# Graph network layer: edge messages summed per destination, then node update

A Trainium2 kernel in raw Bass, and a series of changes to it. Each change is traced through the code, then its result is given.

Edges are handled in pairs of 512-edge groups, and a software pipeline of `BODY = 4` steps per turn runs on the tensor, scalar and vector engines with fixed lags between its stages. The sync queue stores the node table to DRAM, loads edge features and weights into two alternating slots, and fetches one of the eight tiles of every pair in `FETCHED` row by row into `fetched`. From the fifth pair on, `gpsimd` gathers the remaining table rows into `gathered`, a ring of four pairs. The vector engine adds these rows to the edge products in PSUM, the scalar engine applies the relu, and the tensor engine multiplies by one-hot windows to sum per destination node. `pre_ready` frees a place of the ring, while `gather_in`, `gather_few` and `rows_in` announce that its rows have landed.

## The inputs

The reference program's inputs, by name, type and shape:

~~~text
x: float32 [6250, 128]
src: int32 [106250]
dst: int32 [106250]
edge_attr_64: float32 [106250, 64]
edge_weight: float32 [106250]
L0_gnn_We1: float32 [64, 128]
L0_gnn_be1: float32 [128]
L0_gnn_We2: float32 [128, 128]
L0_gnn_be2: float32 [128]
L0_gnn_Wt: float32 [1, 128]
L0_gnn_bt: float32 [128]
L0_gnn_Wn1: float32 [256, 128]
L0_gnn_bn1: float32 [128]
L0_gnn_Wn2: float32 [128, 128]
L0_gnn_bn2: float32 [128]
~~~

## The kernel

This version passes the check below. Parts that the changes do not touch are left out, as marked.

~~~python
from contextlib import ExitStack
import concourse.bass as bass
from concourse import mybir
ALU = mybir.AluOpType
ACT = mybir.ActivationFunctionType
AX_X = mybir.AxisListType.X
F32 = mybir.dt.float32
BF16 = mybir.dt.bfloat16
I32 = mybir.dt.int32
DVE_ENGINE = mybir.EngineType.DVE
PE_ENGINE = mybir.EngineType.PE
SP_ENGINE = mybir.EngineType.SP
ACT_ENGINE = mybir.EngineType.Activation
P = 128
TILES = 4
GE = TILES * P
SG = 4
SE = SG * GE
W = 64
EPS = 1e-5
NEWTON = 3
NEWTON_START = 0x5f375a86
RSTD_STEPS = 3 + 3 * NEWTON
BT = 4
XCH = 2
RING = 4
PAIR = 2
PE2 = PAIR * GE
EF_LAG, MSG_LAG, H_LAG, SUM_LAG, ADD_LAG, SUPER_LAG = 1, 2, 3, 3, 4, 6
RAW, RAW_BEFORE = 8, 4
FETCH_SUPERS = 6
ORDER = [0, 2, 1, 3]
SRC_AT, DST_AT = 7, 15
def gnn_kernel(nc, x, src, dst, edge_attr, edge_weight, We1, be1, We2, be2, Wt, bt, Wn1, bn1, Wn2, bn2, out):
    N, C = x.shape
    E, F = edge_attr.shape
    SUPERS = 1 + E // SE
    G = SUPERS * SG
    SHARED = SUPERS * SE - E
    PAIRS = G // PAIR
    BODY = 4
    SLOTS = PAIR * BODY
    TURNS = SUPERS // 2
    SPAN_TABLES = 4
    SUFFIX_STEPS = next(n for n in range(16) if 1 << n >= SUPERS)
    STEPS = PAIRS + SUPER_LAG - 1
    PERIOD, FIRST = FETCH_SUPERS // 2, 2
    assert (TURNS - FIRST) % PERIOD == 0
    FETCHED = [2 * (m + FETCH_SUPERS) for m in range(2, SUPERS - FETCH_SUPERS + 1, FETCH_SUPERS)]
    ROWS = [P, G - P]
    BN = BT * P
    FULL = N // BN
    LAST = N - FULL * BN
    BLOCKS = [(P, BT)] * FULL + [(LAST, 1)]
    CHUNKS = FULL // XCH
    JOBS = BLOCKS + [(P, BT)] * RAW_BEFORE
    ZERO = -(-(N + W) // len(BLOCKS))
    assert C == P and F == 64 and E % SE and SUPERS % 2 == 0 and P < G <= 2 * P
    assert FULL % XCH == 0 and 0 < LAST <= P and 0 < SHARED <= GE
    assert TILES * C == BT * C and BT * C == BN and RAW == 2 * SG == SLOTS and RAW_BEFORE == SG
    table = nc.dram_tensor("node_table", (N, C), F32).ap()
    spans_dram = nc.dram_tensor("spans_dram", (G, 2), I32).ap()
    with ExitStack() as ctx:
        def sb(name, shape, dt=F32):
            return ctx.enter_context(nc.sbuf_tensor(name, shape, dt))
        def psum(name, shape):
            return ctx.enter_context(nc.psum_tensor(name, shape, F32))
        def sem(name):
            return ctx.enter_context(nc.semaphore(name))
# ... lines 70 to 77 left out
        bn2_all = sb("bn2_all", [P, C])
        x_sb = sb("x_sb", [P, len(BLOCKS), BT * C])
        staged_own = sb("staged_own", [P, 3, BT * C])
        raw_own = sb("raw_own", [P, RAW - RAW_BEFORE, GE])
        acc = sb("acc", [P, 2, N + W])
        sums, counts = acc[:, 0, :], acc[:, 1, :]
        zero_c = sb("zero_c", [P, 1])
        src_rows = sb("src_rows", [P, 2, GE], I32)
        dst_rows = sb("dst_rows", [P, 2, GE], I32)
        span_f = sb("span_f", [P, 2, 2])
        span_i = sb("span_i", [P, 2, 2], I32)
        src_e = sb("src_e", [P, G, TILES], I32)
        raw_e = sb("raw_e", [P, RAW, TILES], I32)
        dst_e = sb("dst_e", [P, G, TILES])
        dst_more = sb("dst_more", [P, TILES])
        fetched = sb("fetched", [P, 2, C])
        spans = sb("spans", [1, G, 2], I32)
        widths = sb("widths", [1, G])
        widest = sb("widest", [1, SUPERS], I32)
        widest_all = sb("widest_all", [1, 1], I32)
        least_from = sb("least_from", [1, 2, 2 * SUPERS])
        lowest = sb("lowest", [1, SUPERS], I32)
        ea = [sb(f"ea{i}", [P, SG, TILES * F]) for i in range(2)]
        ew = [sb(f"ew{i}", [P, SG, GE]) for i in range(2)]
        eaT = sb("eaT", [P, 2, PAIR * 2 * P])
        h1 = sb("h1", [P, 2, PE2])
        tw = sb("tw", [P, 2, PE2])
        efw = sb("efw", [P, 2, PE2])
        gathered = sb("gathered", [P, SLOTS, GE])
        h = sb("h", [P, SLOTS, GE])
        onehot = sb("onehot", [P, 2, PAIR * TILES, W])
# ... lines 109 to 133 left out
        raw_xT = onehot[:, 1, :, :].rearrange("p t w -> p (t w)")
        wn1_in, weights_in, late_in, src_in, dst_in = (
            sem(n) for n in ("wn1_in", "weights_in", "late_in", "src_in", "dst_in"))
        x_in = [sem(f"x_in{i}") for i in range(CHUNKS + 1)]
        table_out = [sem(f"table_out{i}") for i in range(3)]
        span_out, spans_in = sem("span_out"), sem("spans_in")
        ea_in = [sem(f"ea_in{i}") for i in range(2)]
        ew_in = [sem(f"ew_in{i}") for i in range(2)]
        raw_e_in = [sem(f"raw_e_in{i}") for i in range(3)]
        raw_in = [sem(f"raw_in{i}") for i in range(RAW)]
        gather_in = [sem(f"gather_in{i}") for i in range(BODY)]
        last_gather_in = [sem(f"last_gather_in{i}") for i in range(1 + TILES)]
        y_out, rows_in, gather_few = (sem(n) for n in ("y_out", "rows_in", "gather_few"))
        fetched_in = [sem(f"fetched_in{i}") for i in range(2)]
        ident_ready, zero_ready, window_ids_ready, tables_zero = (
            sem(n) for n in ("ident_ready", "zero_ready", "window_ids_ready", "tables_zero"))
        xT_ps, xT_ready, table_ps, table_ready = (sem(n) for n in ("xT_ps", "xT_ready", "table_ps", "table_ready"))
        raw_xT_ps, raw_xT_ready, raw_ps, raw_ready = (
            sem(n) for n in ("raw_xT_ps", "raw_xT_ready", "raw_ps", "raw_ready"))
        src_cast, dst_cast, dst_moved = sem("src_cast"), sem("dst_cast"), sem("dst_moved")
        dst_shifted = sem("dst_shifted")
        src_ps, dst_ps, src_e_ready, dst_e_ready = (
            sem(n) for n in ("src_ps", "dst_ps", "src_e_ready", "dst_e_ready"))
        span_found, span_ready, spans_ready = (sem(n) for n in ("span_found", "span_ready", "spans_ready"))
        eaT_ps, eaT_ready, h1_ps, h1_ready, tw_ready = (
            sem(n) for n in ("eaT_ps", "eaT_ready", "h1_ps", "h1_ready", "tw_ready"))
        ef_ps, efw_ready, msg_ps, pre_ready, h_ready = (
            sem(n) for n in ("ef_ps", "efw_ready", "msg_ps", "pre_ready", "h_ready"))
        onehot_ready, hits_ready, last_counted = (sem(n) for n in ("onehot_ready", "hits_ready", "last_counted"))
        sum_ps, sums_ready, acc_added, y_copied = (
            sem(n) for n in ("sum_ps", "sums_ready", "acc_added", "y_copied"))
        last_pre, last_h = sem("last_pre"), sem("last_h")
        more_first, more_onehot, more_moved, more_hits, more_counted, more_sum, more_added = (
            sem(n) for n in ("more_first", "more_onehot", "more_moved", "more_hits", "more_counted", "more_sum",
                             "more_added"))
        staged, lowest_step, mean_var_ready = sem("staged"), sem("lowest_step"), sem("mean_var_ready")
# ... lines 170 to 183 left out
        def tiled(a):
            return a.rearrange("p (t c) -> p t c", c=C)
# ... lines 186 to 191 left out
        def by_block(a):
            return a[0:FULL * BN].rearrange("(b p t) c -> p b (t c)", p=P, t=BT), a[FULL * BN:N]
        x_blocks, x_last = by_block(x)
        out_blocks, out_last = by_block(out)
        table_blocks, table_last = by_block(table)
        def wait(eng, semaphore, value):
            if not (isinstance(value, int) and value <= 0):
                eng.wait_ge(semaphore, value)
        def wait_table(eng):
            for r, n in enumerate((RING, RING, len(BLOCKS) - 2 * RING)):
                eng.wait_ge(table_out[r], 16 * n)
        def live(i, k, lag):
            return not isinstance(i, int) or 0 <= i * BODY + k - lag < PAIRS
        def upto(n):
            return min(n, PAIRS) if isinstance(n, int) else n
        def super_at(i, k):
            return i * 2 + (k - SUPER_LAG) // 2
        def super_live(i, k):
            return k % 2 == 0 and (not isinstance(i, int) or 0 <= super_at(i, k) < SUPERS)
        def super_place(k):
            return (k - SUPER_LAG) * PAIR % SLOTS
        checked, period = {}, {}
        def straight_line(eng, step, finish):
            for s in range(STEPS):
                if s == BODY:
                    eng.wait_ge(spans_ready, SPAN_TABLES)
                    eng.nop(nofuse=True)
                step(s // BODY, s % BODY)
                finish(s // BODY, s % BODY)
        def main_loop(eng, engine, step, finish, end, held):
            checked[engine] = False
            for k in range(BODY):
                step(0, k)
            before = dict(held)
            eng.wait_ge(spans_ready, SPAN_TABLES)
            eng.nop(nofuse=True)
            most = nc.values_load(widest_all[0:1, 0:1], engines=(engine,), min_val=0, max_val=N - 1)
            with eng.If(most < W):
                for s in range(BODY, STEPS):
                    step(s // BODY, s % BODY)
                    finish(s // BODY, s % BODY)
                eng.nop(nofuse=True)
                end()
            with eng.Else():
                checked[engine] = True
                held.clear()
                held.update(before)
                for k in range(BODY):
                    step(1, k)
                    finish(1, k)
                held.clear()
                with eng.Fori(0, (TURNS - FIRST) // PERIOD) as n:
                    for c in range(PERIOD):
                        period[engine] = n, c
                        for k in range(BODY):
                            step(n * PERIOD + (FIRST + c), k)
                            finish(n * PERIOD + (FIRST + c), k)
                held.clear()
                for s in range(PAIRS, STEPS):
                    step(s // BODY, s % BODY)
                    finish(s // BODY, s % BODY)
                eng.nop(nofuse=True)
                end()
        STAGE, TILE, Y, SCALE, ROWS_AT = 0, 1, 3, 0, 1
        def count_blocks(eng, name):
            blocks = eng.alloc_register(name)
            eng.reg_mov(blocks, 0)
            return blocks
        def lowest_of(engine, i):
            return nc.values_load(lowest[0:1, bass.ds(i * 2 - 2, 1)], engines=(engine,), min_val=0, max_val=N - 1)
        def finish_one(eng, blocks, low, work, last):
            b = eng.snap(blocks, min_val=0, max_val=FULL)
            with eng.If(low - b * BN >= BN):
                work(eng.snap(blocks, min_val=0, max_val=FULL - 1))
                if last:
                    eng.reg_add(blocks, blocks, 1)
        def widest_of(engine, m):
            return nc.values_load(widest[0:1, bass.ds(m, 1)], engines=(engine,), min_val=0, max_val=N - 1)
        def span_of(engine, g):
            return (nc.values_load(spans[0:1, bass.ds(g, 1), 0], engines=(engine,), min_val=0, max_val=N - 1),
                    nc.values_load(spans[0:1, bass.ds(g, 1), 1], engines=(engine,), min_val=0, max_val=N - 1))
        def least_of(engine, g):
            return nc.values_load_multi_w_load_instructions(
                spans[0:1, bass.ds(g, PAIR), 0], engines=(engine,), min_val=0, max_val=N - 1,
                skip_runtime_bounds_check_because="the least of the group's nodes, which the inputs bound")[1]
# ... lines 277 to 288 left out
        N_WEIGHTS = len(loads_act) + len(loads_sp)
        @block.sync
        def _(sp):
            def load_x(c):
                sp.dma_start(x_sb[:, c * XCH:(c + 1) * XCH, :],
                             x_blocks[:, c * XCH:(c + 1) * XCH, :]).then_inc(x_in[c], 16)
            def load_rows(tile, a, landed):
                last, first, second = by_group(a)
                for to, of in ((tile[0:SG, 0, :], last), (tile[SG:P, 0, :], first), (tile[0:ROWS[1], 1, :], second)):
                    sp.dma_start(to, of).then_inc(landed, 16)
            def load_edges(slot, start):
                sp.dma_start(ea[slot][:, :, :],
                             edge_attr[bass.ds(start, SE), :].rearrange("(g p j) f -> p g (j f)", p=P, j=TILES))\
                    .then_inc(ea_in[slot], 16)
            def load_weights_of(slot, start):
                sp.dma_start(ew[slot][:, :, :].rearrange("p g e -> p (g e)"),
                             edge_weight[bass.ds(start, SE)].rearrange("(a e) -> a e", a=1).to_broadcast([P, SE]))\
                    .then_inc(ew_in[slot], 16)
# ... lines 307 to 311 left out
            for c in range(CHUNKS):
# ... lines 313 to 315 left out
                if c == 3:
                    load_raw_e(2, 4, 8)
                    load_rows(src_rows, src, src_in)
            sp.dma_start(x_sb[0:LAST, FULL, 0:C], x_last).then_inc(x_in[CHUNKS], 16)
            load_rows(dst_rows, dst, dst_in)
            for to, of in loads_sp:
                sp.dma_start(to, of).then_inc(weights_in, 16)
            for b, (rows, n) in enumerate(BLOCKS):
                sp.wait_ge(table_ready, b + 1)
                sp.dma_start(table_blocks[:, b, :] if b < FULL else table_last,
                             table_sb[b][0:rows, 0:n * C]).then_inc(table_out[min(b // RING, 2)], 16)
                if b == RING:
                    load_edges(0, E - SE)
            load_weights_of(0, E - SE)
            sp.wait_ge(span_ready, 2)
            for r in range(2):
                sp.dma_start(spans_dram[r * P:r * P + ROWS[r], :], span_i[0:ROWS[r], r, :]).then_inc(span_out, 16)
            load_edges(1, 0)
            sp.wait_ge(span_out, 32)
            sp.dma_start(spans[:, :, :], spans_dram.rearrange("(a g) k -> a g k", a=1)).then_inc(spans_in, 16)
            for to, of in loads_late:
                sp.dma_start(to, of).then_inc(late_in, 16)
            load_weights_of(1, 0)
            def fetch_rows(n, part, parts):
                g = FETCHED[n] * PAIR + PAIR - 1
                rows = src_rows[g % P:g % P + 1, g // P, :].rearrange("a (p j) -> a p j", j=TILES)
                at = [q * P // parts for q in (part, part + 1)]
                if part == 0 and n > 1:
                    sp.wait_ge(pre_ready, FETCHED[n - 2] + 1)
                _, picked = nc.values_load_multi_w_load_instructions(
                    rows[:, at[0]:at[1], ORDER[TILES - 1]], engines=(SP_ENGINE,), min_val=0, max_val=N - 1,
                    skip_runtime_bounds_check_because="the sources of the group's edges, which the inputs bound")
                for p, row in enumerate(picked, at[0]):
                    sp.dma_start(fetched[p:p + 1, n % 2, :], table[bass.ds(row, 1), :]).then_inc(fetched_in[n % 2], 16)
            def hand_over(n):
                p = FETCHED[n]
                sp.wait_ge(fetched_in[n % 2], 16 * P * (n // 2 + 1))
                sp.wait_ge(pre_ready, p - (BODY - 1))
                sp.dma_start(gathered[:, p % BODY * PAIR + PAIR - 1, (TILES - 1) * C:TILES * C], fetched[:, n % 2, :])\
                    .then_inc(rows_in, 16)
            wait_table(sp)
            for m in range(2, SUPERS):
                n, part = (m - 2) // FETCH_SUPERS, (m - 2) % FETCH_SUPERS
                sp.wait_ge(eaT_ps, (m - 1) * 2)
                load_edges(m % 2, (m - 1) * SE)
                if part == 1 and n > 0:
                    hand_over(n - 1)
                if n < len(FETCHED):
                    fetch_rows(n, 2 * part, 2 * FETCH_SUPERS)
                sp.wait_ge(tw_ready, (m - 1) * 2)
                load_weights_of(m % 2, (m - 1) * SE)
                if n < len(FETCHED):
                    fetch_rows(n, 2 * part + 1, 2 * FETCH_SUPERS)
            if (SUPERS - 2) // FETCH_SUPERS * FETCH_SUPERS == SUPERS - 2:
                hand_over(len(FETCHED) - 1)
            sp.wait_ge(last.y_done, 1)
            sp.dma_start(out_last, x_sb[0:LAST, FULL, 0:C]).then_inc(y_out, 16)
        @block.gpsimd
        def _(pool):
            pool.memset(ident[:, :], 0.0).then_inc(ident_ready, 1)
            pool.wait_ge(ident_ready, 1)
            pool.affine_select(out=ident[:, :], in_=ident[:, :], compare_op=ALU.not_equal, fill=1.0,
                               base=0, pattern=[[-1, P]], channel_multiplier=1).then_inc(ident_ready, 1)
            pool.iota(window_ids[:, :], pattern=[[1, W]], base=0, channel_multiplier=0,
                      allow_small_or_imprecise_dtypes=True).then_inc(window_ids_ready, 1)
            pool.memset(zero_c[:, :], 0.0).then_inc(zero_ready, 1)
            def gather_rows(to, rows, index, landed):
                pool.indirect_dma_start(to, None, rows, bass.IndirectOffsetOnAxis(index, 0)).then_inc(landed, 16)
            for g in range(RAW):
                if g % 2 == 0 and g <= SG:
                    pool.wait_ge(raw_e_in[g // 2], 16)
                for t in range(TILES):
                    gather_rows(raw_rows[g][:, t * C:(t + 1) * C], x, raw_e[:, g, ORDER[t]:ORDER[t] + 1], raw_in[g])
            pool.wait_ge(src_e_ready, 2)
            wait_table(pool)
            for p in range(RAW // PAIR, PAIRS):
                if p >= RAW // PAIR + BODY:
                    pool.wait_ge(pre_ready, p - (BODY - 1))
                    pool.nop(nofuse=True)
                for q in range(PAIR):
                    for t in range(TILES):
                        if p < PAIRS - 1:
                            landed = gather_few if p in FETCHED else gather_in[p % BODY]
                        else:
                            landed = last_gather_in[0 if q == 0 else 1 + t]
                        if not (p in FETCHED and (q, t) == (PAIR - 1, TILES - 1)):
                            gather_rows(gathered[:, p % BODY * PAIR + q, t * C:(t + 1) * C], table,
                                        src_e[:, p * PAIR + q, t:t + 1], landed)
        @block.scalar
        def _(act):
            for to, of in loads_first:
                act.dma_start(to, of).then_inc(wn1_in, 16)
            for to, of in loads_act:
                act.dma_start(to, of).then_inc(weights_in, 16)
            act.wait_ge(zero_ready, 1)
            nc.scalar.activation(shift[:, 0:1], zero_c[:, :], ACT.Sigmoid).then_inc(full.y_done, 1)
            def zero_counts(b):
                at = slice(b * ZERO, min(N + W, (b + 1) * ZERO))
                nc.scalar.activation(counts[:, at], zero_c[:, :].to_broadcast([P, at.stop - at.start]), ACT.Copy)\
                    .then_inc(tables_zero, 1)
            for b, (rows, n) in enumerate(JOBS):
                act.wait_ge(xT_ps, b + 1)
                wait(act, table_ps, b - (RING - 1))
                nc.scalar.activation(xT[:, b % RING, 0:n, 0:rows],
                                     xT_banks[b % 2].rearrange("p (t n) -> p t n", t=BT)[:, 0:n, 0:rows],
                                     ACT.Copy).then_inc(xT_ready, 1)
                if b < len(BLOCKS):
                    zero_counts(b)
            for b in range(2):
# ... lines 425 to 438 left out
            def relu(at):
                return nc.scalar.activation(at, at, ACT.Relu)
# ... lines 441 to 446 left out
            def copy_raw(n):
                act.wait_ge(raw_xT_ps, n + 1)
                nc.scalar.activation(raw_xT, raw_bank, ACT.Copy).then_inc(raw_xT_ready, 1)
            def step(i, k):
                s = i * BODY + k
                if live(i, k, ADD_LAG):
                    copy_sums(s - ADD_LAG, k - ADD_LAG)
                if TILE < k <= TILE + BT // 2 and 1 <= i < TURNS:
                    if k == TILE + 1:
                        low["now"] = lowest_of(ACT_ENGINE, i)
                    finish_one(act, blocks, low["now"], lambda b: copy_tiles((k - TILE - 1) * 2), False)
                if live(i, k, H_LAG):
                    g = s - H_LAG
                    at = g % BODY * PAIR
                    if g < PAIRS - 1:
                        act.wait_ge(pre_ready, g + 1)
                        relu(h[:, at:at + PAIR, :].rearrange("p q e -> p (q e)")).then_inc(h_ready, 1)
                    else:
                        relu_last(at)
                if live(i, k, 0):
                    act.wait_ge(eaT_ps, s + 1)
                    nc.scalar.activation(eaT[:, k % 2, :], psT[:, :], ACT.Copy).then_inc(eaT_ready, 1)
                if s < RAW - RAW_BEFORE - 1:
                    copy_raw(s)
                if s == 0:
                    act.wait_ge(table_out[0], 16 * RING)
                    relu_h1(s)
                    act.wait_ge(table_out[1], 16 * RING)
                if live(i, k, 0):
                    if s % 2 == 0:
                        act.wait_ge(ew_in[s // 2 % 2], s // BODY * 16 + 16)
                    wait(act, efw_ready, s - 1)
                    nc.scalar.activation(
                        tw[:, s % 2, :].rearrange("c (o i m) -> c o i m", o=2, i=2),
                        ew[s // 2 % 2][:, s % 2 * PAIR:(s % 2 + 1) * PAIR, :]
                        .rearrange("c q (p i o) -> c o i (q p)", i=2, o=2),
                        ACT.Sigmoid, bias=bt_c[:, :], scale=wt_c[:, :]).then_inc(tw_ready, 1)
                    if s:
                        relu_h1(s)
                if s == RAW - RAW_BEFORE - 2:
                    copy_raw(s + 1)
# ... lines 488 to 491 left out
            def copy_tiles(t):
                nc.scalar.activation(y_rows[:, t:t + 2, :].rearrange("p t c -> p (t c)"), y_ps, ACT.Copy)\
                    .then_inc(y_copied, 1)
# ... lines 495 to 501 left out
            def make_block(b):
                make_rows(full, b, range(BT))
                store_block(b)
            def store_block(b):
                act.wait_ge(full.y_done, b * BT + (BT + full.free))
                act.dma_start(out_blocks[:, bass.ds(b, 1), :], x_sb[:, bass.ds(b, 1), :]).then_inc(y_out, 16)
            def finish(i, k):
                if k == ROWS_AT and 2 <= i <= TURNS:
                    finish_one(act, blocks, low["now"], make_block, True)
# ... lines 511 to 513 left out
            with act.If(b < FULL):
# ... lines 515 to 517 left out
                with act.If(b < FULL - 1):
                    with act.Fori(b + 1, FULL) as b:
                        make_block(b)
            act.wait_ge(y_out, 16 * (FULL + 1))
        @block.tensor
        def _(pe):
# ... lines 524 to 529 left out
            def transpose_x(b):
                rows, n = JOBS[b]
                if b >= len(BLOCKS):
                    pe.wait_ge(raw_in[b - len(BLOCKS)], 16 * TILES)
                elif b % XCH == 0:
                    pe.wait_ge(x_in[b // XCH], 16)
# ... lines 536 to 594 left out
            def multiply_tile(rows, room, at, bank):
                nc.tensor.matmul(bank, room.sums[:, at], wn2[:, :], start=True, stop=False)
                return nc.tensor.matmul(bank, room.counts[:, at], bn2_all[:, :], start=False, stop=True)
# ... lines 598 to 605 left out
            def add_up(to, k, q, t):
                return nc.tensor.matmul(to, h[:, (k - SUM_LAG) % BODY * PAIR + q, t * C:(t + 1) * C],
                                        onehot[:, (k - SUM_LAG) % 2, q * TILES + t, :],
                                        start=(t == 0), stop=(t == TILES - 1))
            def step(i, k):
                s = i * BODY + k
                if checked[PE_ENGINE] and super_live(i, k):
                    more_windows(super_at(i, k), s, k, widest_of(PE_ENGINE, super_at(i, k)))
                raw = isinstance(i, int) and i == 0
                if k == TILE and not (isinstance(i, int) and not 1 <= i < TURNS):
                    low["now"] = lowest_of(PE_ENGINE, i)
                if raw and k == 3:
                    raw_product(3)
                    pe.wait_ge(late_in, 32)
                if live(i, k, 0):
                    wait(pe, eaT_ready, s)
                    if k % 2 == 0:
                        pe.wait_ge(ea_in[k // 2], i * 16 + 16)
                    for q in range(PAIR):
                        for a in range(2):
                            mm = nc.tensor.transpose(psT[:, (a * PAIR + q) * P:(a * PAIR + q + 1) * P],
                                                     ea[k // 2][:, k % 2 * PAIR + q, a * P:(a + 1) * P], ident[:, :])
                    mm.then_inc(eaT_ps, 1)
                if raw and k < 3:
                    raw_transposes(k)
                if not (raw and k == SUM_LAG):
                    sums_step(i, k, s)
                if live(i, k, MSG_LAG):
                    g = s - MSG_LAG
                    pe.wait_ge(efw_ready, g + 1)
                    for q in range(PAIR):
                        for t in range(TILES):
                            of = slice((t * PAIR + q) * P, (t * PAIR + q + 1) * P)
                            mm = nc.tensor.matmul(psM[:, q, t * P:(t + 1) * P], efw[:, (k - MSG_LAG) % 2, of],
                                                  wn1[:, 1, :], start=True, stop=True)
                    mm.then_inc(msg_ps, 1)
                if raw and k == SUM_LAG:
                    pe.wait_ge(raw_ready, RAW - RAW_BEFORE)
                    sums_step(i, k, s)
                if live(i, k, 0):
                    pe.wait_ge(eaT_ready, s + 1)
                    if raw and k == 0:
                        pe.wait_ge(dst_e_ready, 2)
                    for a in range(2):
                        mm = nc.tensor.matmul(psH[:, a, :], we1[a * F:(a + 1) * F, :],
                                              eaT[a * F:(a + 1) * F, k % 2, :], start=True, stop=True)
                    mm.then_inc(h1_ps, 1)
                if raw and k in (0, 2):
                    raw_product(k)
                if live(i, k, EF_LAG):
                    if raw and k == EF_LAG:
                        pe.wait_ge(table_ready, len(JOBS))
                        pe.wait_ge(h1_ready, 1)
                    if isinstance(i, int) and s - EF_LAG == PAIRS - 1:
                        pe.wait_ge(h1_ready, PAIRS)
                    for r in range(2):
                        mm = nc.tensor.matmul(psE[:, r, :], we2[:, :], h1[:, (k - EF_LAG) % 2, r * GE:(r + 1) * GE],
                                              start=True, stop=True)
                    mm.then_inc(ef_ps, 1)
                if raw and k == 1:
                    raw_product(1)
                if raw and k == 2:
                    raw_transposes(3)
# ... lines 669 to 682 left out
            def sum_last(k):
                pe.wait_ge(sums_ready, PAIRS - 1)
                for q in range(PAIR):
                    for t in range(TILES):
                        pe.wait_ge(last_h, 1 if q == 0 else 2 + t)
                        mm = add_up(last_sums[q], k, q, t)
                    mm.then_inc(sum_ps, 1)
# ... lines 690 to 696 left out
            def raw_product(n):
# ... lines 698 to 701 left out
                mm.then_inc(raw_ps, 1)
            def finish(i, k):
                pass
            def finish_all(b):
# ... lines 706 to 711 left out
            def finish_last():
                pe.wait_ge(acc_added, G)
                multiply_tile(LAST, last, slice(0, LAST), last.bank[0:LAST, 0:C]).then_inc(last.y_ps, 1)
            def end():
# ... lines 716 to 718 left out
                with pe.If(b < FULL):
# ... lines 720 to 728 left out
                    for q in range(BT):
                        nc.tensor.matmul(end_banks[q], full.sums[:, q * P:(q + 1) * P], wn2[:, :],
                                         start=False, stop=True).then_inc(end_ps if q < BT - 1 else full.y_ps, 1)
                    with pe.If(b < FULL - 1):
                        with pe.Fori(b + 1, FULL) as b:
# ... lines 734 to 739 left out
        def _(dve):
            def cast(a, rows, b, done):
                nc.vector.tensor_copy(ids_f[0:ROWS[b], a, b, :], rows[0:ROWS[b], b, :]).then_inc(done, 1)
# ... lines 743 to 750 left out
            def move_ids(b):
                nc.vector.tensor_scalar(ids_f[0:ROWS[b], 1, b, :], ids_f[0:ROWS[b], 1, b, :],
                                        span_f[0:ROWS[b], b, 0:1], None, ALU.subtract).then_inc(dst_shifted, 1)
            def add_bias(to, bank):
                rows, n = to.shape[0], to.shape[1] // C
                return nc.vector.tensor_tensor(
                    tiled(to), tiled(bank[0:rows, 0:n * C]),
                    bn1_all[0:rows, :].rearrange("p (a c) -> p a c", a=1).to_broadcast([rows, n, C]), ALU.add)
# ... lines 759 to 763 left out
            def find_lowest():
                dve.wait_ge(spans_in, 16)
                nc.vector.tensor_tensor(widths[:, :], spans[:, :, 1], spans[:, :, 0], ALU.subtract)\
                    .then_inc(spans_ready, 1)
                nc.vector.memset(least_from[:, :, :], float(N)).then_inc(lowest_step, 1)
                dve.wait_ge(spans_ready, 1)
                nc.vector.tensor_reduce(widest[:, :], widths[:, :].rearrange("a (m g) -> a m g", g=SG), AX_X, ALU.max)\
                    .then_inc(spans_ready, 1)
                dve.wait_ge(lowest_step, 1)
                nc.vector.tensor_reduce(least_from[:, 0, 0:SUPERS], spans[:, :, 0].rearrange("a (m g) -> a m g", g=SG),
                                        AX_X, ALU.min).then_inc(lowest_step, 1)
                dve.wait_ge(spans_ready, 2)
                nc.vector.tensor_reduce(widest_all[:, :], widest[:, :], AX_X, ALU.max).then_inc(spans_ready, 1)
                for n in range(SUFFIX_STEPS):
                    dve.wait_ge(lowest_step, n + 2)
                    nc.vector.tensor_tensor(least_from[:, (n + 1) % 2, 0:SUPERS], least_from[:, n % 2, 0:SUPERS],
                                            least_from[:, n % 2, 1 << n:(1 << n) + SUPERS], ALU.min)\
                        .then_inc(lowest_step, 1)
                dve.wait_ge(lowest_step, SUFFIX_STEPS + 2)
                nc.vector.tensor_copy(lowest[:, :], least_from[:, SUFFIX_STEPS % 2, 0:SUPERS]).then_inc(spans_ready, 1)
            def ids_part(b):
                if b == 5:
# ... lines 786 to 813 left out
            dve.wait_ge(weights_in, 16 * N_WEIGHTS)
            dve.wait_ge(tables_zero, 1 + len(BLOCKS))
            windows = dve.alloc_register("dve_windows")
            dve.reg_mov(windows, 0)
            wide_groups = dve.alloc_register("dve_wide_groups")
            dve.reg_mov(wide_groups, 0)
            def dst_of(g):
                return dst_e[:, bass.ds(g, 1), :].rearrange("p a t -> p (a t)")
# ... lines 822 to 826 left out
            def add_tiles(to, hot):
                return nc.vector.tensor_reduce(to, hot.rearrange("p t w -> p w t"), AX_X, ALU.add)
            def add_at(to, lo, what):
                at = to[:, bass.ds(lo, W)]
                return nc.vector.tensor_tensor(at, at, what, ALU.add)
            def add_found(lo, place, q):
                at = acc[:, :, bass.ds(lo, W)]
                return nc.vector.tensor_tensor(at, at, found[:, place, q, :, :], ALU.add)
            def more_windows(m, s, wide):
                with dve.If(wide >= W):
                    dve.wait_ge(acc_added, upto(s - ADD_LAG) * PAIR)
                    for q in range(SG):
                        lo, hi = span_of(DVE_ENGINE, m * SG + q)
                        with dve.If(hi - lo >= W):
                            dve.reg_add(wide_groups, wide_groups, 1)
                            nc.vector.tensor_scalar(dst_more[:, :], dst_of(m * SG + q), -float(W), None, ALU.add)\
                                .then_inc(more_first, 1)
                            dve.wait_ge(more_first, dve.snap(wide_groups, min_val=1))
                            dve.nop(nofuse=True)
                            with dve.Fori(lo + W, hi + 1, W) as at:
# ... lines 847 to 860 left out
            ahead = {}
            def add_last(lo, place):
                g = G - 1
                dve.wait_ge(acc_added, g)
                add_at(counts, lo, found[:, place, 1, 1, :]).then_inc(last_counted, 1)
                if not checked[DVE_ENGINE]:
                    stage_first_counts()
                dve.wait_ge(sums_ready, PAIRS + 1)
                add_at(sums, lo, found[:, place, 1, 0, :]).then_inc(acc_added, 1)
            def make_pre(to, of, rows):
                return nc.vector.tensor_tensor(to, of, rows, ALU.add)
            def hot(g, k, q):
                find_hits(onehot[:, (k - MSG_LAG) % 2, q * TILES:(q + 1) * TILES, :],
                          dst_e[:, bass.ds(g * PAIR + q, 1), :].rearrange("p a t -> p (a t)")).then_inc(onehot_ready, 1)
            def step(i, k):
                s = i * BODY + k
# ... lines 877 to 900 left out
                if live(i, k, MSG_LAG):
# ... lines 902 to 904 left out
                    nc.vector.tensor_reduce(
                        found[:, (k - MSG_LAG) % BODY, :, 1, :],
                        onehot[:, (k - MSG_LAG) % 2, :, :].rearrange("p (q t) w -> p q w t", q=PAIR), AX_X, ALU.add)\
                        .then_inc(hits_ready, 1)
                if isinstance(i, int) and s == 0:
                    add_raw_bias(0)
                if live(i, k, MSG_LAG):
                    g = s - MSG_LAG
                    place = (k - MSG_LAG) % BODY
                    at = slice(place * PAIR, (place + 1) * PAIR)
                    dve.wait_ge(msg_ps, g + 1)
                    if isinstance(g, int) and g == PAIRS - 1:
                        pre_last(place * PAIR)
                    else:
                        if isinstance(g, int) and g < RAW // PAIR:
                            rows = raw_pairs[g]
                            if g < RAW_BEFORE // PAIR:
                                dve.wait_ge(table_ready, len(BLOCKS) + (g + 1) * PAIR)
                            else:
                                dve.wait_ge(raw_ready, (g + 1) * PAIR - RAW_BEFORE)
                        else:
                            rows = gathered[:, at, :]
                            wait_rows(i, k, place)
                        make_pre(h[:, at, :], psM[:, :, :], rows).then_inc(pre_ready, 1)
                if isinstance(i, int) and s == 2:
                    add_raw_bias(2)
                if live(i, k, EF_LAG):
                    g = s - EF_LAG
                    dve.wait_ge(ef_ps, g + 1)
                    if isinstance(i, int) and s < ADD_LAG:
                        dve.wait_ge(tw_ready, g + 1)
                    nc.vector.scalar_tensor_tensor(efw[:, (k - EF_LAG) % 2, :],
                                                   psE[:, :, :].rearrange("p r e -> p (r e)"), be2_c[:, :],
                                                   tw[:, (k - EF_LAG) % 2, :], ALU.add, ALU.mult)\
                        .then_inc(efw_ready, 1)
                if isinstance(i, int) and s == 1:
                    add_raw_bias(1)
                    find_lowest()
                if k < BODY - 1 and live(i, k + 1, ADD_LAG):
                    ahead[k + 1] = least_of(DVE_ENGINE, (s + 1 - ADD_LAG) * PAIR)
            def wait_rows(i, k, place):
                whole = 16 * TILES * PAIR
                if place != FETCHED[0] % BODY:
                    dve.wait_ge(gather_in[place], (i - 1 if k < MSG_LAG else i) * whole)
                    return
                n, c = period[DVE_ENGINE] if not isinstance(i, int) else divmod(i - FIRST, PERIOD) if i >= FIRST else (0, -1)
                if c < PERIOD - 1:
                    dve.wait_ge(gather_in[place], n * ((PERIOD - 1) * whole) + (FIRST + c) * whole)
                else:
                    dve.wait_ge(gather_few, n * (whole - 16) + (whole - 16))
                    dve.wait_ge(rows_in, n * 16 + 16)
            def add_raw_bias(n):
                dve.wait_ge(raw_ps, n + 1)
                add_bias(raw_rows[RAW_BEFORE + n], raw_bank).then_inc(raw_ready, 1)
            def pre_last(at):
                dve.wait_ge(last_gather_in[0], 16 * TILES)
                make_pre(h[:, at, :], psM[:, 0, :], gathered[:, at, :]).then_inc(last_pre, 1)
                for t in range(TILES):
                    of = slice(t * C, (t + 1) * C)
                    dve.wait_ge(last_gather_in[1 + t], 16)
                    make_pre(h[:, at + 1, of], psM[:, 1, of], gathered[:, at + 1, of]).then_inc(last_pre, 1)
            blocks = count_blocks(dve, "dve_blocks")
            def stage_one(b, to, of):
                nc.vector.tensor_copy(to.rearrange("c (t p) -> c t p", t=BT),
                                      of[:, bass.ds(b * BN, BN)].rearrange("c (p t) -> c t p", t=BT))\
                    .then_inc(staged, 1)
            def stage(b):
                stage_one(b, staged_counts, counts)
                stage_one(b, staged_sums, sums)
# ... lines 974 to 1028 left out
            def block_scale(b):
                moments(full, b, BT)
                scale(full, b, full.at)
            low = {}
            def finish(i, k):
                if k == SCALE and not (isinstance(i, int) and not 2 <= i <= TURNS):
                    finish_one(dve, blocks, lowest_of(DVE_ENGINE, i - 1), block_scale, True)
                if k == STAGE and not (isinstance(i, int) and not 1 <= i < TURNS):
                    wait(dve, acc_added, i * SLOTS - SLOTS)
                    low["now"] = lowest_of(DVE_ENGINE, i)
                    finish_one(dve, blocks, low["now"], stage, False)
                if k == Y and not (isinstance(i, int) and not 1 <= i < TURNS):
                    finish_one(dve, blocks, low["now"], block_y, False)
# ... lines 1042 to 1097 left out
_INS = ['x', 'src', 'dst', 'edge_attr_64', 'edge_weight', 'L0_gnn_We1', 'L0_gnn_be1', 'L0_gnn_We2', 'L0_gnn_be2',
        'L0_gnn_Wt', 'L0_gnn_bt', 'L0_gnn_Wn1', 'L0_gnn_bn1', 'L0_gnn_Wn2', 'L0_gnn_bn2']
_OUT = ((6250, 128), 'float32')
def kernel(**inputs):
# ... lines 1102 to 1107 left out
    for name in _INS:
        a = _np.ascontiguousarray(inputs[name])
        arrays[f"in_{name}"] = a
        args.append(nc.dram_tensor(f"in_{name}", a.shape, _mybir.dt.from_np(a.dtype), kind="ExternalInput").ap())
    shape, dtype = _OUT
    args.append(nc.dram_tensor("out_y", shape, _mybir.dt.from_np(_np.dtype(dtype)), kind="ExternalOutput").ap())
# ... lines 1114 to 1117 left out
~~~

## The check

Each version is built for the chip and then run in the instruction-level simulator with its race detector on. The run must end, and the outputs must be finite and agree with the reference within bounds. A version can fail by a data race (a PSUM bank conflict among them), a semaphore race, a deadlock, NaN or inf, wrong values, a read of memory that it has not written, or a refusal by the build. The simulator fills memory that was never written with NaN and refuses most reads of bytes that still belong to an earlier tile.

## Change 1, to the kernel above

~~~diff
--- before.py
+++ after.py
@@ -9,7 +9,6 @@
 I32 = mybir.dt.int32
 DVE_ENGINE = mybir.EngineType.DVE
 PE_ENGINE = mybir.EngineType.PE
-SP_ENGINE = mybir.EngineType.SP
 ACT_ENGINE = mybir.EngineType.Activation
 P = 128
 TILES = 4
@@ -28,7 +27,6 @@
 PE2 = PAIR * GE
 EF_LAG, MSG_LAG, H_LAG, SUM_LAG, ADD_LAG, SUPER_LAG = 1, 2, 3, 3, 4, 6
 RAW, RAW_BEFORE = 8, 4
-FETCH_SUPERS = 6
 ORDER = [0, 2, 1, 3]
 SRC_AT, DST_AT = 7, 15
 def gnn_kernel(nc, x, src, dst, edge_attr, edge_weight, We1, be1, We2, be2, Wt, bt, Wn1, bn1, Wn2, bn2, out):
@@ -44,9 +42,6 @@
     SPAN_TABLES = 4
     SUFFIX_STEPS = next(n for n in range(16) if 1 << n >= SUPERS)
     STEPS = PAIRS + SUPER_LAG - 1
-    PERIOD, FIRST = FETCH_SUPERS // 2, 2
-    assert (TURNS - FIRST) % PERIOD == 0
-    FETCHED = [2 * (m + FETCH_SUPERS) for m in range(2, SUPERS - FETCH_SUPERS + 1, FETCH_SUPERS)]
     ROWS = [P, G - P]
     BN = BT * P
     FULL = N // BN
@@ -90,7 +85,6 @@
         raw_e = sb("raw_e", [P, RAW, TILES], I32)
         dst_e = sb("dst_e", [P, G, TILES])
         dst_more = sb("dst_more", [P, TILES])
-        fetched = sb("fetched", [P, 2, C])
         spans = sb("spans", [1, G, 2], I32)
         widths = sb("widths", [1, G])
         widest = sb("widest", [1, SUPERS], I32)
@@ -240,12 +234,10 @@
                     step(1, k)
                     finish(1, k)
                 held.clear()
-                with eng.Fori(0, (TURNS - FIRST) // PERIOD) as n:
-                    for c in range(PERIOD):
-                        period[engine] = n, c
-                        for k in range(BODY):
-                            step(n * PERIOD + (FIRST + c), k)
-                            finish(n * PERIOD + (FIRST + c), k)
+                with eng.Fori(2, TURNS) as i:
+                    for k in range(BODY):
+                        step(i, k)
+                        finish(i, k)
                 held.clear()
                 for s in range(PAIRS, STEPS):
                     step(s // BODY, s % BODY)
@@ -336,38 +328,11 @@
             for to, of in loads_late:
                 sp.dma_start(to, of).then_inc(late_in, 16)
             load_weights_of(1, 0)
-            def fetch_rows(n, part, parts):
-                g = FETCHED[n] * PAIR + PAIR - 1
-                rows = src_rows[g % P:g % P + 1, g // P, :].rearrange("a (p j) -> a p j", j=TILES)
-                at = [q * P // parts for q in (part, part + 1)]
-                if part == 0 and n > 1:
-                    sp.wait_ge(pre_ready, FETCHED[n - 2] + 1)
-                _, picked = nc.values_load_multi_w_load_instructions(
-                    rows[:, at[0]:at[1], ORDER[TILES - 1]], engines=(SP_ENGINE,), min_val=0, max_val=N - 1,
-                    skip_runtime_bounds_check_because="the sources of the group's edges, which the inputs bound")
-                for p, row in enumerate(picked, at[0]):
-                    sp.dma_start(fetched[p:p + 1, n % 2, :], table[bass.ds(row, 1), :]).then_inc(fetched_in[n % 2], 16)
-            def hand_over(n):
-                p = FETCHED[n]
-                sp.wait_ge(fetched_in[n % 2], 16 * P * (n // 2 + 1))
-                sp.wait_ge(pre_ready, p - (BODY - 1))
-                sp.dma_start(gathered[:, p % BODY * PAIR + PAIR - 1, (TILES - 1) * C:TILES * C], fetched[:, n % 2, :])\
-                    .then_inc(rows_in, 16)
-            wait_table(sp)
             for m in range(2, SUPERS):
-                n, part = (m - 2) // FETCH_SUPERS, (m - 2) % FETCH_SUPERS
                 sp.wait_ge(eaT_ps, (m - 1) * 2)
                 load_edges(m % 2, (m - 1) * SE)
-                if part == 1 and n > 0:
-                    hand_over(n - 1)
-                if n < len(FETCHED):
-                    fetch_rows(n, 2 * part, 2 * FETCH_SUPERS)
                 sp.wait_ge(tw_ready, (m - 1) * 2)
                 load_weights_of(m % 2, (m - 1) * SE)
-                if n < len(FETCHED):
-                    fetch_rows(n, 2 * part + 1, 2 * FETCH_SUPERS)
-            if (SUPERS - 2) // FETCH_SUPERS * FETCH_SUPERS == SUPERS - 2:
-                hand_over(len(FETCHED) - 1)
             sp.wait_ge(last.y_done, 1)
             sp.dma_start(out_last, x_sb[0:LAST, FULL, 0:C]).then_inc(y_out, 16)
         @block.gpsimd
@@ -395,12 +360,11 @@
                 for q in range(PAIR):
                     for t in range(TILES):
                         if p < PAIRS - 1:
-                            landed = gather_few if p in FETCHED else gather_in[p % BODY]
+                            landed = gather_in[p % BODY]
                         else:
                             landed = last_gather_in[0 if q == 0 else 1 + t]
-                        if not (p in FETCHED and (q, t) == (PAIR - 1, TILES - 1)):
-                            gather_rows(gathered[:, p % BODY * PAIR + q, t * C:(t + 1) * C], table,
-                                        src_e[:, p * PAIR + q, t:t + 1], landed)
+                        gather_rows(gathered[:, p % BODY * PAIR + q, t * C:(t + 1) * C], table,
+                                    src_e[:, p * PAIR + q, t:t + 1], landed)
         @block.scalar
         def _(act):
             for to, of in loads_first:
@@ -924,7 +888,7 @@
                                 dve.wait_ge(raw_ready, (g + 1) * PAIR - RAW_BEFORE)
                         else:
                             rows = gathered[:, at, :]
-                            wait_rows(i, k, place)
+                            dve.wait_ge(gather_in[place], (i - 1 if k < MSG_LAG else i) * (16 * TILES * PAIR))
                         make_pre(h[:, at, :], psM[:, :, :], rows).then_inc(pre_ready, 1)
                 if isinstance(i, int) and s == 2:
                     add_raw_bias(2)
@@ -942,17 +906,6 @@
                     find_lowest()
                 if k < BODY - 1 and live(i, k + 1, ADD_LAG):
                     ahead[k + 1] = least_of(DVE_ENGINE, (s + 1 - ADD_LAG) * PAIR)
-            def wait_rows(i, k, place):
-                whole = 16 * TILES * PAIR
-                if place != FETCHED[0] % BODY:
-                    dve.wait_ge(gather_in[place], (i - 1 if k < MSG_LAG else i) * whole)
-                    return
-                n, c = period[DVE_ENGINE] if not isinstance(i, int) else divmod(i - FIRST, PERIOD) if i >= FIRST else (0, -1)
-                if c < PERIOD - 1:
-                    dve.wait_ge(gather_in[place], n * ((PERIOD - 1) * whole) + (FIRST + c) * whole)
-                else:
-                    dve.wait_ge(gather_few, n * (whole - 16) + (whole - 16))
-                    dve.wait_ge(rows_in, n * 16 + 16)
             def add_raw_bias(n):
                 dve.wait_ge(raw_ps, n + 1)
                 add_bias(raw_rows[RAW_BEFORE + n], raw_bank).then_inc(raw_ready, 1)
~~~

The change removes the path by which the sync queue fetches some rows into `fetched` and hands them to `gathered`, so that every row is gathered by `gpsimd`, and it makes the main loop a plain `Fori(2, TURNS)`. Two things are to be checked: whether each wait on `gather_in[place]` equals the count posted through that pair's gathers, and whether no remaining line depends on the removed names or `wait_table(sp)`.

For each pair `p` from 4 up to the one before the last, `gpsimd` now runs 8 gathers of 16 on `gather_in[p % BODY]`, which is 128 per pair. The vector engine handles pair `g = s - MSG_LAG`. With `k >= MSG_LAG` this is `4 * i + place`, the `i`-th gathered pair of its place, and the wait is `i * 128`. With `k < MSG_LAG` it is `4 * (i - 1) + place`, and the wait is `(i - 1) * 128`. Pair `g + 4` cannot add to the count early, because `pool.wait_ge(pre_ready, p - (BODY - 1))` holds its gathers until pair `g` has been read. Each awaited count therefore means that the whole pair has landed.

The removed names stood in `fetch_rows`, `hand_over`, `wait_rows`, the sync loop, the old loop header and the gather condition, and the diff rewrites all of these. `Fori(2, TURNS)` visits the same turns as `n * PERIOD + (FIRST + c)` did. The sync queue read `table` in `fetch_rows`, which is gone, and `wait_table(pool)` still stands before the gathers from `table`.

Verdict: it passes the check.

Result: the version passed the check.

## Change 2, on top of change 1

This one passes the check and is taken as given; a later change starts from it.

~~~diff
--- before.py
+++ after.py
@@ -137,8 +137,7 @@
         raw_in = [sem(f"raw_in{i}") for i in range(RAW)]
         gather_in = [sem(f"gather_in{i}") for i in range(BODY)]
         last_gather_in = [sem(f"last_gather_in{i}") for i in range(1 + TILES)]
-        y_out, rows_in, gather_few = (sem(n) for n in ("y_out", "rows_in", "gather_few"))
-        fetched_in = [sem(f"fetched_in{i}") for i in range(2)]
+        y_out = sem("y_out")
         ident_ready, zero_ready, window_ids_ready, tables_zero = (
             sem(n) for n in ("ident_ready", "zero_ready", "window_ids_ready", "tables_zero"))
         xT_ps, xT_ready, table_ps, table_ready = (sem(n) for n in ("xT_ps", "xT_ready", "table_ps", "table_ready"))
@@ -204,7 +203,7 @@
             return k % 2 == 0 and (not isinstance(i, int) or 0 <= super_at(i, k) < SUPERS)
         def super_place(k):
             return (k - SUPER_LAG) * PAIR % SLOTS
-        checked, period = {}, {}
+        checked = {}
         def straight_line(eng, step, finish):
             for s in range(STEPS):
                 if s == BODY:
~~~

## Change 3, to the kernel above

~~~diff
--- before.py
+++ after.py
@@ -395,12 +395,11 @@
                 for q in range(PAIR):
                     for t in range(TILES):
                         if p < PAIRS - 1:
-                            landed = gather_few if p in FETCHED else gather_in[p % BODY]
+                            landed = gather_in[p % BODY]
                         else:
                             landed = last_gather_in[0 if q == 0 else 1 + t]
-                        if not (p in FETCHED and (q, t) == (PAIR - 1, TILES - 1)):
-                            gather_rows(gathered[:, p % BODY * PAIR + q, t * C:(t + 1) * C], table,
-                                        src_e[:, p * PAIR + q, t:t + 1], landed)
+                        gather_rows(gathered[:, p % BODY * PAIR + q, t * C:(t + 1) * C], table,
+                                    src_e[:, p * PAIR + q, t:t + 1], landed)
         @block.scalar
         def _(act):
             for to, of in loads_first:
~~~

The change makes `gpsimd` gather every row of every pair from the fifth on and count all of these but the last on `gather_in[p % BODY]`, leaving `fetch_rows`, `hand_over` and `wait_rows` as they are. Two things are to be checked: whether each semaphore that `wait_rows` waits on still reaches its count, and whether every part of `gathered` has one writer or ordered writers for each pair.

`FETCHED` begins 16, 28, so its pairs have place 0. For pair 16 `wait_rows` has `c` = 2 and waits for 112 on `gather_few` and 16 on `rows_in`. `hand_over` still posts `rows_in`, but `gather_few` was posted through the line that now reads `landed = gather_in[p % BODY]`. It stays at 0, so the vector engine would park at pair 16.

For the same pair the gather with `(q, t)` = (1, 3) writes `gathered[:, 1, 384:512]`, and `hand_over(0)` writes exactly that part. Both wait for `pre_ready` at 13, which shows that pair 12 was read and `gather_in[0]` had reached 384. Pair 16's gathers carry it to 512, and the sync queue's waits on `fetched_in[0]`, `eaT_ps` and `tw_ready` do not cover that.

The Trainium skill's page "DMA: Bandwidth & Descriptors" says that only a completion semaphore orders two DMAs, so these two writes race. Neither needs pair 16 to be read: `eaT_ps` at 16 counts steps 0 to 15, and pair 16 is read in step 18. The race is therefore met before the deadlock.

Verdict: it fails with a data race.

Result: the version failed with a data race.

~~~text
RaceCondition: Single-core race (core 0)
WRITE(gathered) without proper synchronization with prior op WRITE(gathered) that updates gather_in0 to 512, but this WRITE only waited on gather_in0 >= 384. Both are SDMA packets (numbered per (queue, engine) ring, over the whole run, in the order their producers registered them): prior is packets on SWDGE queue 0 (qPoolDynamic) engines 0,1,2,3,4,5,6,7,8,9,10,11,12,13,14,15 (#135 on engine 0); current is packets on HWDGE queue of SP (qSPDynamicHW) engines 0,1,2,3,4,5,6,7,8,9,10,11,12,13,14,15 (#205 on engine 0): different DMA queues, and nothing but a waited semaphore orders packets across qu [cut]
[cut]
~~~

## Change 4, on top of change 2

~~~diff
--- before.py
+++ after.py
@@ -9,6 +9,7 @@
 I32 = mybir.dt.int32
 DVE_ENGINE = mybir.EngineType.DVE
 PE_ENGINE = mybir.EngineType.PE
+SP_ENGINE = mybir.EngineType.SP
 ACT_ENGINE = mybir.EngineType.Activation
 P = 128
 TILES = 4
@@ -27,6 +28,7 @@
 PE2 = PAIR * GE
 EF_LAG, MSG_LAG, H_LAG, SUM_LAG, ADD_LAG, SUPER_LAG = 1, 2, 3, 3, 4, 6
 RAW, RAW_BEFORE = 8, 4
+FETCH_SUPERS = 6
 ORDER = [0, 2, 1, 3]
 SRC_AT, DST_AT = 7, 15
 def gnn_kernel(nc, x, src, dst, edge_attr, edge_weight, We1, be1, We2, be2, Wt, bt, Wn1, bn1, Wn2, bn2, out):
@@ -42,6 +44,7 @@
     SPAN_TABLES = 4
     SUFFIX_STEPS = next(n for n in range(16) if 1 << n >= SUPERS)
     STEPS = PAIRS + SUPER_LAG - 1
+    FETCHED = [2 * (m + FETCH_SUPERS) for m in range(2, SUPERS - FETCH_SUPERS + 1, FETCH_SUPERS)]
     ROWS = [P, G - P]
     BN = BT * P
     FULL = N // BN
@@ -85,6 +88,7 @@
         raw_e = sb("raw_e", [P, RAW, TILES], I32)
         dst_e = sb("dst_e", [P, G, TILES])
         dst_more = sb("dst_more", [P, TILES])
+        fetched = sb("fetched", [P, 2, C])
         spans = sb("spans", [1, G, 2], I32)
         widths = sb("widths", [1, G])
         widest = sb("widest", [1, SUPERS], I32)
@@ -137,7 +141,7 @@
         raw_in = [sem(f"raw_in{i}") for i in range(RAW)]
         gather_in = [sem(f"gather_in{i}") for i in range(BODY)]
         last_gather_in = [sem(f"last_gather_in{i}") for i in range(1 + TILES)]
-        y_out = sem("y_out")
+        y_out, fetched_in = sem("y_out"), sem("fetched_in")
         ident_ready, zero_ready, window_ids_ready, tables_zero = (
             sem(n) for n in ("ident_ready", "zero_ready", "window_ids_ready", "tables_zero"))
         xT_ps, xT_ready, table_ps, table_ready = (sem(n) for n in ("xT_ps", "xT_ready", "table_ps", "table_ready"))
@@ -327,11 +331,38 @@
             for to, of in loads_late:
                 sp.dma_start(to, of).then_inc(late_in, 16)
             load_weights_of(1, 0)
+            def fetch_rows(n, part, parts):
+                g = FETCHED[n] * PAIR + PAIR - 1
+                rows = src_rows[g % P:g % P + 1, g // P, :].rearrange("a (p j) -> a p j", j=TILES)
+                at = [q * P // parts for q in (part, part + 1)]
+                if part == 0 and n > 1:
+                    sp.wait_ge(pre_ready, FETCHED[n - 2] + 1)
+                _, picked = nc.values_load_multi_w_load_instructions(
+                    rows[:, at[0]:at[1], ORDER[TILES - 1]], engines=(SP_ENGINE,), min_val=0, max_val=N - 1,
+                    skip_runtime_bounds_check_because="the sources of the group's edges, which the inputs bound")
+                for p, row in enumerate(picked, at[0]):
+                    sp.dma_start(fetched[p:p + 1, n % 2, :], table[bass.ds(row, 1), :]).then_inc(fetched_in, 16)
+            def hand_over(n):
+                p = FETCHED[n]
+                sp.wait_ge(fetched_in, 16 * P * (n + 1))
+                sp.wait_ge(pre_ready, p - (BODY - 1))
+                sp.dma_start(gathered[:, p % BODY * PAIR + PAIR - 1, (TILES - 1) * C:TILES * C], fetched[:, n % 2, :])\
+                    .then_inc(gather_in[p % BODY], 16)
+            wait_table(sp)
             for m in range(2, SUPERS):
+                n, part = (m - 2) // FETCH_SUPERS, (m - 2) % FETCH_SUPERS
                 sp.wait_ge(eaT_ps, (m - 1) * 2)
                 load_edges(m % 2, (m - 1) * SE)
+                if part == 1 and n > 0:
+                    hand_over(n - 1)
+                if n < len(FETCHED):
+                    fetch_rows(n, 2 * part, 2 * FETCH_SUPERS)
                 sp.wait_ge(tw_ready, (m - 1) * 2)
                 load_weights_of(m % 2, (m - 1) * SE)
+                if n < len(FETCHED):
+                    fetch_rows(n, 2 * part + 1, 2 * FETCH_SUPERS)
+            if (SUPERS - 2) // FETCH_SUPERS * FETCH_SUPERS == SUPERS - 2:
+                hand_over(len(FETCHED) - 1)
             sp.wait_ge(last.y_done, 1)
             sp.dma_start(out_last, x_sb[0:LAST, FULL, 0:C]).then_inc(y_out, 16)
         @block.gpsimd
@@ -362,8 +393,9 @@
                             landed = gather_in[p % BODY]
                         else:
                             landed = last_gather_in[0 if q == 0 else 1 + t]
-                        gather_rows(gathered[:, p % BODY * PAIR + q, t * C:(t + 1) * C], table,
-                                    src_e[:, p * PAIR + q, t:t + 1], landed)
+                        if not (p in FETCHED and (q, t) == (PAIR - 1, TILES - 1)):
+                            gather_rows(gathered[:, p % BODY * PAIR + q, t * C:(t + 1) * C], table,
+                                        src_e[:, p * PAIR + q, t:t + 1], landed)
         @block.scalar
         def _(act):
             for to, of in loads_first:
~~~

The change restores the sync queue's row fetches for the pairs in `FETCHED`, with one `fetched_in` for both halves of `fetched` and `hand_over` counting on `gather_in[p % BODY]`. Two things are to be checked: whether `fetched_in` at `16 * P * (n + 1)` implies that every row of `fetched[:, n % 2, :]` has landed, and whether `gather_in[place]` reaches its awaited count only once the whole pair has landed.

Batch `n` is 128 row DMAs of 16 each, and `hand_over(0)` waits for `fetched_in` at 2048. The sync loop calls it at `m` = 9, where `part` is 1 and `n` is 1. At `m` = 8, `fetch_rows(1, 0, 12)` and `fetch_rows(1, 1, 12)` have already issued rows 0 to 20 of batch 1 on the same semaphore. The wait `if part == 0 and n > 1` skips batch 1, and the waits on `eaT_ps` and `tw_ready` say nothing of `fetched`. So 2048 + 336 can be posted, and 21 rows of batch 1 can stand in for rows of batch 0 still in flight. The Trainium skill's page "DMA: Bandwidth & Descriptors" states that completion is not FIFO per issuing engine, so the count does not prove that `fetched[:, 0, :]` has landed, and rows not yet written may be copied.

On `gather_in[0]`, the awaited 512 equals 384 plus pair 16's 7 gathers of 16 and one hand-over of 16. Pair 20 is held by `pre_ready` at 17, so it cannot add to that count early. The semaphore race is on `fetched_in`.

Verdict: it fails with a semaphore race.

Result: the version failed with a semaphore race.

~~~text
SemaphoreRace: SP (I-1199) waits for semaphore $142 fetched_in >= 2048, which can be met by SP (I-138) (incremented it to 16), SP (I-143) (incremented it to 32), SP (I-148) (incremented it to 48), SP (I-153) (incremented it to 64), SP (I-158) (incremented it to 80), SP (I-163) (incremented it to 96), SP (I-168) (incremented it to 112), SP (I-173) (incremented it to 128), SP (I-178) (incremented it to 144), SP (I-183) (incremented it to 160), SP (I-213) (incremented it to 176), SP (I-218) (incremented it to 192), SP (I-223) (incremented it to 208), SP (I-228) (incremented it to 224), SP (I-233) (incremented it to 240), SP (I-238) (incremented it to 256), SP (I-243) (incremented it to 272), SP (I-248) (incremented it to 288), SP (I-253) (incremented it to 304), SP (I-258) (incremented it to 320), SP (I-263) (incremented it to 336), SP (I-293) (incremented it to 352), SP (I-298) (incremented it to 368), SP (I-303) (incremented it to 384), SP (I-308) (incremented it to 400), SP (I-313) (incremented it to 416), SP (I-318) (incremented it to 432), SP (I-323) (incremented it to 448), SP (I-328) (incremented it to 464), SP (I-333) (incremented it to 480), SP (I-338) (incremented it to 496), SP (I-343) (incremented it to 512), SP (I-371) (incremented it to 528), SP (I-376) (incremented it [cut]
~~~
